# A change to a kernel

A Trainium2 kernel in Tile for eight cores. Each change is traced through the code before it is run; then its result is given, and at the end why.

## The inputs

From the reference program:

~~~python
kernel_name = 'mk_xattn_ffn_d1_seqx_r4_d0751e'
~~~

The reference program's inputs, by name, type and shape, before any split over the cores:

~~~text
x: bfloat16 [16, 256, 256]
ctx_1024: bfloat16 [16, 256, 256]
L0_ffn_gate_w: bfloat16 [8, 256]
L0_ffn_gate_b: bfloat16 [8]
L0_ffn_w1: bfloat16 [8, 1024, 256]
L0_ffn_b1: bfloat16 [8, 1024]
L0_ffn_w2: bfloat16 [8, 256, 1024]
L0_ffn_b2: bfloat16 [8, 256]
~~~

## The kernel

This version passes the check below.

~~~python
import math
import concourse.bass as bass
from concourse import mybir
from concourse.kernels.custom_comms.operand import get_peer_info
from concourse.libnrt import ArmIdentity, PhysicalAddress
bf = mybir.dt.bfloat16
f32 = mybir.dt.float32
f16 = mybir.dt.float16
i32 = mybir.dt.int32
u32 = mybir.dt.uint32
A = mybir.AluOpType
AF = mybir.ActivationFunctionType
AX = mybir.AxisListType
ET = mybir.EngineType
GROUPS = [list(range(8))]
MASK = -1.0e18
EPS = 1e-5
C = 32
ES = 128
XCENG = "VVVV"
RELU = "SSSSSSSS SSSSSSSS SSSSSSSS SSSSSSSS".split()
ORDER = """
LNa:1 LNa:0 LNb:1 LNb:0 LNa:2 LNs:1 XC:0 LNa:3 VT:2 QK:0,1 GCa: QK:0,3 LNs:0 LNb:2 QK:0,2 QKs:0,3 GCb: GCd: LNb:3 QK:0,0
LNs:3 XC:3 QKs:0,2 QK:3,3 QK:3,1 VT:3 QKs:0,0 VT:1 QKs:0,1 QK:3,0 VT:0 QK:3,2 QKs:3,3 LNs:2 MX:0 XC:2 EXp:0 QK:2,0
QKs:3,1 QK:2,1 QK:2,3 EXs:0 QKs:3,2 QKs:3,0 AV:0,2 AV:0,1 WT2p:0 AV:0,3 GCt: WT2p:1 MX:3 WT2s:0 DNa:0 EXp:3 AVs:0,3
AV:0,0 DNb:0 QK:2,2 EXs:3 AVs:0,2 GCc: WT2s:1 DNa:3 AV:3,1 AVs:0,0 AVs:0,1 AV:3,2 WBp: WT1p:1 X1a:0 DNb:3 QKs:2,3 X1b:0
WT1s:1 AV:3,3 R1t:0 QKs:2,1 AV:3,0 R1c:0 BNa:0 QKs:2,2 WBs: BNb:0 R1l:0 XC:1 RS:0 QK:1,0 QKs:2,0 QK:1,2 AVs:3,3 Z:0
R2a:0 MX:2 AVs:3,2 QK:1,3 AVs:3,1 EXp:2 QK:1,1 R2b:0 AVs:3,0 WT1p:0 R2c:0 EXs:2 R2d:0 X1a:3 QKs:1,3 R2e:0 WT1s:0 AV:2,2
AV:2,1 X1b:3 RK:0 QKs:1,1 R2f:0 QKs:1,0 R2g:0 R2h:0 R1t:3 AV:2,3 DP:0 QKs:1,2 BNa:3 DPc:0 AVs:2,3 AV:2,0 MX:1 R1c:3 DS:0
BNb:3 AVs:2,2 R2i:0 DNa:2 RS:3 PTm:0 EXp:1 DNb:2 AVs:2,0 NPC: AVs:2,1 EXs:1 R1l:3 X1a:2 AV:1,1 L1:0,0 PTs:0 R2a:3 L1:0,1
X1b:2 RL:0,0 L1:0,2 R2b:3 AV:1,3 RL:0,1 L1:0,3 Z:3 RL:0,2 L1:0,4 R2c:3 R2d:3 AVs:1,3 R2e:3 RL:0,4 DNa:1 RK:3 RL:0,3
L1:0,5 BNa:2 PTc:0 AVs:1,1 AV:1,2 RL:0,5 L1:0,6 R1t:2 DNb:1 BNb:2 R2f:3 RL:0,6 L1:0,7 R2g:3 AVs:1,2 R1c:2 R2h:3 R2i:3
RL:0,7 AV:1,0 DP:3 PTm:3 AVs:1,0 DPc:3 L2:0,1 X1a:1 PTs:3 X1b:1 DS:3 RS:2 R1l:2 BNa:1 Z:2 YC:0,1 R1t:1 L1:3,0 R2a:2
R1c:1 R2b:2 L1:3,1 R2c:2 R1l:1 R2d:2 PTc:3 RL:3,1 R2e:2 BNb:1 L1:3,2 RS:1 RK:2 L1:3,3 R2f:2 L2:0,0 RL:3,2 R2g:2 R2a:1
Z:1 R2i:2 RL:3,0 R2b:1 R2c:1 RL:3,3 R2h:2 R2d:1 L1:3,4 YC:0,0 DP:2 RL:3,4 L1:3,5 R2e:1 RT:0 DPc:2 RK:1 L1:3,6 R2f:1
RL:3,5 R2g:1 L1:3,7 DS:2 R2i:1 R2h:1 RL:3,6 PTm:1 CB:0 RL:3,7 DP:1 PTs:1 CBv:0 L1:2,0 DPc:1 L1:2,1 GA:0 L2:3,0 DS:1
RL:2,1 PTc:1 RL:2,0 L1:2,2 YC:3,0 L1:2,3 L1:2,4 L2:3,1 RL:2,4 RL:2,3 RL:2,2 PTm:2 L1:2,5 YC:3,1 PTs:2 L1:2,6 RL:2,5 RT:3
L1:2,7 PTc:2 RL:2,6 L1:1,0 RL:2,7 L1:1,1 RL:1,0 L1:1,2 RL:1,1 CB:3 RL:1,2 L1:1,3 CBv:3 L1:1,4 L1:1,5 GA:3 L2:2,0 RL:1,5
RL:1,4 RL:1,3 L1:1,6 YC:2,0 L1:1,7 RL:1,6 L2:2,1 RL:1,7 L2:1,0 YC:2,1 RT:2 L2:1,1 YC:1,0 YC:1,1 CB:2 CBv:2 RT:1 GA:2
CB:1 CBv:1 GA:1
"""
PHYS = {ArmIdentity(k, n=128).logical: k for k in range(128)}
def eight(mask, rank):
    bits = [b for b in range(16) if mask >> b & 1]
    bits = bits[-8:] if rank % 2 else bits[:8]
    return sum(1 << b for b in bits)
def input_shard_spec():
    s = ("core_a", "core_b", "hbm")
    return {"x": (s, None, None), "ctx_1024": (s, None, None)}
def kernel(tc, ins, outs):
    nc = tc.nc
    with (
        tc.sbuf_pool(name="cst", bufs=1) as cst,
        tc.sbuf_pool(name="wk", bufs=4) as wk,
        tc.psum_pool(name="pa", bufs=2) as pa,
        tc.psum_pool(name="pm", bufs=1) as pm,
        tc.psum_pool(name="pf", bufs=3) as pf,
        tc.psum_pool(name="py", bufs=2) as py,
    ):
        rcv = [cst.tile([128, 8, 2, C], bf, name=f"rcv{t}") for t in range(4)]
        yR = [cst.tile([128, 2, 256], bf, name=f"yR{t}") for t in range(4)]
        ev = [cst.tile([128, 8, 256], bf, name=f"ev{t}") for t in range(4)]
        shared = [t[:] for t in rcv + yR + ev]
        with (
            tc.collective(replica_groups=GROUPS, shared_outs=shared, sems=12) as cc,
            tc.manual_schedule(engines={ET.PE, ET.DVE, ET.Activation, ET.Pool, ET.SP}),
        ):
            body(tc, nc, ins, outs, cst, wk, pa, pm, pf, py, cc, rcv, yR, ev)
def body(tc, nc, ins, outs, cst, wk, pa, pm, pf, py, cc, rcv, yR, ev):
    V, G, S, T, Y = nc.vector, nc.gpsimd, nc.scalar, nc.tensor, nc.sync
    x_d = ins["x"].rearrange("a b d -> (a b) d").rearrange("(p j) d -> p j d", p=128)
    c_d = ins["ctx_1024"].rearrange("a b d -> (a b) d").rearrange("(p j) d -> p j d", p=128)
    w1_d, w2_d, b1_d, b2_d = (ins["L0_ffn_" + n] for n in ("w1", "w2", "b1", "b2"))
    gw_d, gb_d = ins["L0_ffn_gate_w"], ins["L0_ffn_gate_b"]
    out_d = outs[0].rearrange("a b d -> (a b) d").rearrange("(r p j) d -> p r j d", r=8, p=128)
    nc.scalar.preload_act_table_set("natural_log_exp_and_others")
    xs = cst.tile([128, 4, 256], bf, name="xs")
    cs = cst.tile([128, 4, 256], bf, name="cs")
    gw_n = cst.tile([8, 256], bf, name="gw_n")
    gb_b = cst.tile([128, 8], bf, name="gb_b")
    Y.dma_start(out=xs[:, 0:2], in_=x_d[:, 0:2])
    S.dma_start(out=cs[:, 0:2], in_=c_d[:, 0:2])
    Y.dma_start(out=gw_n[:], in_=gw_d[:, :])
    Y.dma_start(out=xs[:, 2:4], in_=x_d[:, 2:4])
    S.dma_start(out=cs[:, 2:4], in_=c_d[:, 2:4])
    Y.dma_start(out=gb_b[:], in_=gb_d[:].unsqueeze(0).to_broadcast([128, 8]))
    W1n = cst.tile([128, 8, 256], bf, name="W1n")
    W2n = cst.tile([128, 2, 1024], bf, name="W2n")
    b1n = cst.tile([8, 128], bf, name="b1n")
    b2n = cst.tile([128, 256], bf, name="b2n")
    pid = Y.partition_id()
    Y.dma_start(out=W1n[:], in_=w1_d[bass.ds(pid, 1), :, :].rearrange("a (c p) d -> p (a c) d", p=128))
    Y.dma_start(out=W2n[:], in_=w2_d[bass.ds(pid, 1), :, :].rearrange("a (c p) d -> p (a c) d", p=128))
    Y.dma_start(out=b1n[:], in_=b1_d[bass.ds(pid, 1), :].rearrange("a (c p) -> (a c) p", p=128))
    Y.dma_start(out=b2n[:], in_=b2_d[bass.ds(pid, 1), :].to_broadcast([128, 256]))
    idb = cst.tile([128, 128], bf, name="idb")
    msk = cst.tile([128, 16, 16], bf, name="msk")
    ones_b = cst.tile([128, 128], bf, name="ones_b")
    tri = cst.tile([128, 128], bf, name="tri")
    idh = cst.tile([128, 128], f16, name="idh")
    idf = cst.tile([128, 128], f32, name="idf")
    io8 = cst.tile([128, 8], f32, name="io8")
    ioS = cst.tile([128, 8, C], f16, name="ioS")
    eC = cst.tile([1, 8], bf, name="eC")
    zb = cst.tile([128, 512], bf, name="zb")
    epsc = cst.tile([128, 2], f32, name="epsc")
    pi = cst.tile([128, 2], i32, name="pi")
    pf_ = cst.tile([128, 2], f32, name="pf_")
    npc = cst.tile([128, 1], f32, name="npc")
    gb = cst.tile([128, 8], f32, name="gb")
    V.memset(epsc[:, 0:1], EPS)
    V.memset(epsc[:, 1:2], math.log(0.25))
    V.memset(zb[:], 0.0)
    V.memset(ones_b[:], 1.0)
    V.memset(msk[:], 0.0)
    G.affine_select(out=idb[:], in_=ones_b[:], pattern=[[-1, 128]], compare_op=A.is_equal, fill=0.0,
                    base=0, channel_multiplier=1)
    G.affine_select(out=msk[:], in_=msk[:], pattern=[[1, 16], [-1, 16]], compare_op=A.is_ge, fill=MASK,
                    base=0, channel_multiplier=0)
    G.affine_select(out=tri[:], in_=ones_b[:], pattern=[[1, 128]], compare_op=A.is_ge, fill=0.0,
                    base=0, channel_multiplier=-1)
    G.iota(io8[:], [[1, 8]], base=0, channel_multiplier=0, allow_small_or_imprecise_dtypes=True)
    G.iota(eC[:], [[ES, 8]], base=0, channel_multiplier=0, allow_small_or_imprecise_dtypes=True)
    G.iota(pi[:, 0:1], [[1, 1]], base=0, channel_multiplier=1)
    G.iota(ioS[:], [[ES, 8], [1, C]], base=1, channel_multiplier=0, allow_small_or_imprecise_dtypes=True)
    V.tensor_copy(out=idf[:], in_=idb[:])
    V.tensor_copy(out=idh[:], in_=idb[:])
    small = pm.tile([128, 512], f32, name="small")
    def warm(n):
        w = pf.tile([128, 512], f32, tag="f", name="warm")
        for _ in range(n):
            T.matmul(w[:], idb[:], zb[:], start=True, stop=True)
    gT = cst.tile([128, 2, 8], f32, name="gT")
    gwf = cst.tile([8, 256], f32, name="gwf")
    gsum = cst.tile([8, 2], f32, name="gsum")
    gwc = cst.tile([8, 256], f32, name="gwc")
    def GCa():
        S.activation(out=gwf[:], in_=gw_n[:], func=AF.Identity, accum_out=gsum[:, 0:1])
    def GCb():
        S.mul(gsum[:, 1:2], gsum[:, 0:1], -1.0 / 256)
    def GCd():
        S.activation(out=gwc[:], in_=gwf[:], func=AF.Identity, bias=gsum[:, 1:2])
    def GCt():
        for dc in range(2):
            T.transpose(small[:, 480 + dc * 8:488 + dc * 8], gwc[:, dc * 128:dc * 128 + 128], idf[0:8, 0:8])
    def GCc():
        S.copy(out=gT[:].rearrange("p a b -> p (a b)"), in_=small[:, 480:496])
    def NPC():
        V.tensor_scalar(out=pi[:, 1:2], in0=pi[:, 0:1], scalar1=4, scalar2=None, op0=A.arith_shift_right)
        V.tensor_copy(out=pf_[:], in_=pi[:])
        V.tensor_scalar(out=npc[:], in0=pf_[:, 1:2], scalar1=float(16 - ES), scalar2=pf_[:, 0:1], op0=A.mult, op1=A.subtract)
        V.tensor_scalar(out=npc[:], in0=npc[:], scalar1=-1.0, scalar2=None, op0=A.add)
    vt = cst.tile([128, 4, 16, 16], bf, name="vt")
    xc = cst.tile([128, 4, 256], bf, name="xc")
    QB = [(4 * b, 4 * b + 4, 4 * b + 4) for b in range(4)]
    XCE = [{"V": V, "G": G}[c] for c in XCENG]
    class H:
        pass
    st = [H() for _ in range(4)]
    def new(t, name, shape, dt):
        a = wk.tile(shape, dt, tag=name, name=name)
        setattr(st[t], name, a)
        return a
    def LNa(t):
        V.bn_stats(out=new(t, "bs", [128, 6], f32)[:], in_=xs[:, t, :])
    def LNb(t):
        V.bn_aggr(out=new(t, "mv", [128, 2], f32)[:], in_=st[t].bs[:])
    def XC(t):
        XCE[t].tensor_scalar(out=xc[:, t], in0=xs[:, t], scalar1=st[t].mv[:, 0:1], scalar2=None, op0=A.subtract)
    def LNs(t):
        lv = new(t, "lv", [128, 1], f32)
        rq = new(t, "rq", [128, 1], f32)
        S.activation(out=lv[:], in_=st[t].mv[:, 1:2], func=AF.Ln, bias=epsc[:, 0:1])
        S.activation(out=rq[:], in_=lv[:], func=AF.Exp, scale=-0.5, bias=epsc[:, 1:2])
    def VT(t):
        S.copy(out=vt[:, t].rearrange("p d k -> p k d"), in_=cs[:, t, :].rearrange("p (k d) -> p k d", d=16))
    def QK(t, b):
        q0, q1, nk = QB[b]
        p = new(t, f"pq{b}", [128, 4, nk, 16], bf)
        qv = xc[:, t, :].rearrange("p (q d) -> p q d", d=16)
        kv = cs[:, t, :].rearrange("p (k d) -> p k d", d=16)
        (G if b == 1 else V).tensor_tensor(
            out=p[:], in0=qv[:, q0:q1, :].unsqueeze(2).to_broadcast([128, 4, nk, 16]),
            in1=kv[:, 0:nk, :].unsqueeze(1).to_broadcast([128, 4, nk, 16]), op=A.mult)
    def QKs(t, b):
        q0, q1, nk = QB[b]
        if b == 3:
            st[t].sp = pa.tile([128, 512], f32, tag="a", name="sp")[:, 0:256]
            T.matmul(st[t].sp, idb[:], msk[:].rearrange("p q k -> p (q k)"), start=True, stop=True)
        sv = st[t].sp.rearrange("p (q k) -> p q k", k=16)
        for d in range(16):
            T.matmul(sv[:, q0:q1, 0:nk], idb[:], getattr(st[t], f"pq{b}")[:, :, :, d], start=False, stop=d == 15, skip_group_check=True)
    def MX(t):
        ngm = new(t, "ngm", [128, 16], bf)
        V.tensor_reduce(out=ngm[:], in_=st[t].sp.rearrange("p (q k) -> p q k", k=16), axis=AX.X, op=A.max, negate=True)
    def EXp(t):
        T.matmul(st[t].sp.rearrange("p (q k) -> p q k", k=16), idb[:], st[t].ngm[:].unsqueeze(2).to_broadcast([128, 16, 16]),
                 start=False, stop=True, skip_group_check=True)
    def EXs(t):
        E = new(t, "E", [128, 16, 16], bf)
        S.activation(out=E[:].rearrange("p q k -> p (q k)"), in_=st[t].sp, func=AF.Exp, scale=st[t].rq[:])
    def DNa(t):
        V.tensor_reduce(out=new(t, "dn", [128, 16], f32)[:], in_=st[t].E[:], axis=AX.X, op=A.add)
    def DNb(t):
        V.reciprocal(out=new(t, "ri", [128, 16], f32)[:], in_=st[t].dn[:])
    def AV(t, b):
        q0, q1, nk = QB[b]
        p = new(t, f"pv{b}", [128, 4, 16, nk], bf)
        (G if b == 1 else V).tensor_tensor(
            out=p[:], in0=st[t].E[:, q0:q1, 0:nk].unsqueeze(2).to_broadcast([128, 4, 16, nk]),
            in1=vt[:, t, :, 0:nk].unsqueeze(1).to_broadcast([128, 4, 16, nk]), op=A.mult)
    def AVs(t, b):
        q0, q1, nk = QB[b]
        if b == 3:
            st[t].op = pa.tile([128, 512], f32, tag="a", name="op")[:, 0:256]
        ov = st[t].op.rearrange("p (q d) -> p q d", d=16)
        for k in range(nk):
            T.matmul(ov[:, q0:q1, :], idb[:], getattr(st[t], f"pv{b}")[:, :, :, k], start=b == 3 and k == 0, stop=k == nk - 1,
                     skip_group_check=True)
    x1 = [cst.tile([128, 256], f32, name=f"x1_{t}") for t in range(4)]
    def X1a(t):
        on = new(t, "on", [128, 256], f32)
        V.tensor_tensor(out=on[:].rearrange("p (q d) -> p q d", d=16), in0=st[t].op.rearrange("p (q d) -> p q d", d=16),
                        in1=st[t].ri[:].unsqueeze(2).to_broadcast([128, 16, 16]), op=A.mult)
    def X1b(t):
        V.tensor_tensor(out=x1[t][:], in0=st[t].on[:], in1=xs[:, t], op=A.add)
    def R1t(t):
        st[t].xt = pf.tile([128, 512], f32, tag="f", name="xt")
        for dc in range(2):
            T.transpose(st[t].xt[:, dc * 128:dc * 128 + 128], x1[t][:, dc * 128:dc * 128 + 128], idf[:])
    def R1c(t):
        x1T = new(t, "x1T", [128, 2, 128], f32)
        S.copy(out=x1T[:].rearrange("p a b -> p (a b)"), in_=st[t].xt[:, 0:256])
    def R1l(t):
        for dc in range(2):
            T.matmul(small[:, 64 + 8 * t:72 + 8 * t], st[t].x1T[:, dc, :], gT[:, dc, :], start=dc == 0, stop=dc == 1)
    def BNa(t):
        V.bn_stats(out=new(t, "bs2", [128, 6], f32)[:], in_=x1[t][:])
    def BNb(t):
        V.bn_aggr(out=new(t, "mv2", [128, 2], f32)[:], in_=st[t].bs2[:])
    def RS(t):
        lv = new(t, "lv2", [128, 1], f32)
        r = new(t, "r2", [128, 1], f32)
        S.activation(out=lv[:], in_=st[t].mv2[:, 1:2], func=AF.Ln, bias=epsc[:, 0:1])
        S.activation(out=r[:], in_=lv[:], func=AF.Exp, scale=-0.5)
    def R2a(t):
        V.scalar_tensor_tensor(out=new(t, "l1", [128, 8], f32)[:], in0=small[:, 64 + 8 * t:72 + 8 * t], scalar=st[t].r2[:], in1=gb[:],
                               op0=A.mult, op1=A.add)
    def R2b(t):
        V.max(out=new(t, "mx", [128, 8], f32)[:], in_=st[t].l1[:])
    def R2c(t):
        V.max_index(out=new(t, "ix", [128, 8], u32)[:], in_max=st[t].mx[:], in_values=st[t].l1[:])
    def R2d(t):
        V.tensor_copy(out=new(t, "ixf", [128, 1], f32)[:], in_=st[t].ix[:, 0:1])
    def R2e(t):
        V.tensor_scalar(out=new(t, "oh", [128, 8], bf)[:], in0=io8[:], scalar1=st[t].ixf[:], scalar2=None, op0=A.is_equal)
    def RK(t):
        rk = small[:, 96 + 8 * t:104 + 8 * t]
        T.matmul(rk, ones_b[0:1, :], eC[:], start=True, stop=True)
        T.matmul(rk, tri[:], st[t].oh[:], start=False, stop=True, skip_group_check=True)
    def R2f(t):
        V.tensor_tensor(out=new(t, "jr", [128, 8], f32)[:], in0=small[:, 96 + 8 * t:104 + 8 * t], in1=st[t].oh[:], op=A.mult)
    def R2g(t):
        V.tensor_reduce(out=new(t, "sl", [128, 1], f32)[:], in_=st[t].jr[:], axis=AX.X, op=A.add)
    def R2h(t):
        V.tensor_scalar(out=new(t, "pmx", [128, 8 * C], bf)[:], in0=ioS[:].rearrange("p e c -> p (e c)"), scalar1=st[t].sl[:],
                        scalar2=None, op0=A.is_equal)
    def R2i(t):
        V.tensor_copy(out=new(t, "s16", [128, 1], f16)[:], in_=st[t].sl[:])
    def Z(t):
        z = new(t, "z", [128, 256], bf)
        G.tensor_scalar(out=z[:], in0=x1[t][:], scalar1=st[t].mv2[:, 0:1], scalar2=st[t].r2[:], op0=A.subtract, op1=A.mult)
    def DP(t):
        st[t].xp = pf.tile([128, 512], f32, tag="f", name="xp")
        for dc in range(2):
            T.matmul(st[t].xp[:, dc * 256:dc * 256 + 256], st[t].z[:, dc * 128:dc * 128 + 128], st[t].pmx[:], start=True, stop=True)
    def DPc(t):
        snd = new(t, "snd", [128, 8, 2, C], bf)
        S.copy(out=snd[:].rearrange("p e a c -> p a e c"), in_=st[t].xp[:].rearrange("p (a e c) -> p a e c", a=2, c=C))
    def DS(t):
        inc = cc.remote_dma_broadcast_einops(rcv[t][:].rearrange("p r a c -> p r (a c)"), st[t].snd[:].rearrange("p s a c -> p s (a c)"),
                                             remote_sem=cc.sems[t], rearrange="R p S f -> S p R f")
        cc.wait_inc(cc.sems[t], inc, acquire=[rcv[t][:]])
    PT = [cst.tile([128, 2, 128], bf, name=f"PT{t}") for t in range(4)]
    def PTm(t):
        st[t].sr = pf.tile([128, 512], f32, tag="f", name="sr")
        T.matmul(st[t].sr[:, 0:128], st[t].s16[:].to_broadcast([128, 128]), idh[:], start=True, stop=True)
    def PTs(t):
        S.activation(out=new(t, "srw", [128, 128], f16)[:], in_=st[t].sr[:, 0:128], func=AF.Identity, bias=npc[:, 0:1])
    def PTc(t):
        for b in range(2):
            G.tensor_scalar(out=PT[t][:, b, :], in0=st[t].srw[:], scalar1=16.0 * b, scalar2=None, op0=A.is_equal)
    w1T = cst.tile([128, 2, 1024], bf, name="w1T")
    w2T = cst.tile([128, 8, 256], bf, name="w2T")
    b1T = cst.tile([128, 8], f32, name="b1T")
    pws = {}
    def WT1p(dc):
        pw = pws["1", dc] = pf.tile([128, 8, 128], bf, tag="f", name="pw")
        for hc in range(8):
            T.transpose(pw[:, hc, :], W1n[:, hc, dc * 128:dc * 128 + 128], idb[:])
    def WT1s(dc):
        S.copy(out=w1T[:, dc, :], in_=pws["1", dc][:].rearrange("p a b -> p (a b)"))
    def WT2p(q):
        pw = pws["2", q] = pf.tile([128, 4, 2, 128], bf, tag="f", name="pw2")
        for hc in range(4):
            for dc in range(2):
                T.transpose(pw[:, hc, dc, :], W2n[:, dc, (4 * q + hc) * 128:(4 * q + hc) * 128 + 128], idb[:])
    def WT2s(q):
        S.copy(out=w2T[:, 4 * q:4 * q + 4, :].rearrange("p a b -> p (a b)"), in_=pws["2", q][:].rearrange("p a b c -> p (a b c)"))
    def WBp():
        pws["b"] = pf.tile([128, 1024], bf, tag="f", name="pb")
        T.transpose(pws["b"][:, 0:8], b1n[:], idb[0:8, 0:8])
    def WBs():
        S.copy(out=b1T[:], in_=pws["b"][:, 0:8])
    def L1(t, hc):
        hp = st[t].__dict__.setdefault("hp", {})
        hp[hc] = pf.tile([128, 512], f32, tag="f", name="hp")[:, 0:256]
        for dc in range(2):
            mv = rcv[t][:, :, dc, :].rearrange("p r (b c) -> p b r c", c=16)
            T.matmul(hp[hc], w1T[:, dc, hc * 128:hc * 128 + 128], mv, start=dc == 0, stop=dc == 1)
    def RL(t, hc):
        if not hasattr(st[t], "hT"):
            new(t, "hT", [128, 8, 256], bf)
        hT, hp = st[t].hT, st[t].hp[hc]
        if RELU[t][hc] == "S":
            S.activation(out=hT[:, hc, :], in_=hp, func=AF.Relu, bias=b1T[:, hc:hc + 1])
        else:
            V.tensor_scalar(out=hT[:, hc, :], in0=hp, scalar1=b1T[:, hc:hc + 1], scalar2=0.0, op0=A.add, op1=A.max)
    def L2(t, b):
        yp = st[t].__dict__.setdefault("yp", {})
        yp[b] = py.tile([128, 512], f32, tag="y", name="yp")[:, 0:256]
        for hc in range(8):
            T.matmul(yp[b], st[t].hT[:, hc, b * 128:b * 128 + 128], w2T[:, hc, :], start=hc == 0, stop=hc == 7)
    def YC(t, b):
        if not hasattr(st[t], "yS"):
            new(t, "yS", [128, 2, 256], bf)
        V.tensor_tensor(out=st[t].yS[:, b, :], in0=st[t].yp[b], in1=b2n[:], op=A.add)
    def RT(t):
        sem = cc.sems[4 + t]
        inc = cc.remote_dma_broadcast_einops(yR[t][:], st[t].yS[:], remote_sem=sem, rearrange="R (S c) b f -> S (R c) b f")
        cc.wait_inc(sem, inc, acquire=[yR[t][:]])
    def CB(t):
        fp = st[t].fp = py.tile([128, 512], f32, tag="y", name="fp")[:, 0:256]
        for b in range(2):
            T.matmul(fp, PT[t][:, b, :], yR[t][:, b, :], start=b == 0, stop=b == 1)
    def CBv(t):
        V.tensor_tensor(out=new(t, "mine", [128, 256], bf)[:], in0=st[t].fp, in1=x1[t][:], op=A.add)
    def GA(t):
        sem = cc.sems[8 + t]
        for arm in tc.SwitchCoreId([ET.Pool], n=128):
            rank = arm.logical % 8
            dst = PhysicalAddress.from_phys(PHYS[arm.logical - rank])
            info = get_peer_info(arm.pa, dst)
            cc.remote_dma(ev[t][:, rank, :], st[t].mine[:], remote_sem=sem, pid=info.peer_pid,
                          routing_id=info.peer_routing_id, dma_engine_mask=eight(info.peer_dma_mask, rank))
            if rank == 0:
                cc.wait_inc(sem, 64, acquire=[ev[t][:]])
        with tc.If(pid == 0):
            Y.dma_start(out=out_d[:, :, t, :], in_=ev[t][:])
    fns = dict(locals())
    warm(7)
    G.tensor_copy(out=gb[:], in_=gb_b[:])
    for name in ORDER.split():
        fn, args = name.split(":")
        fns[fn](*map(int, filter(None, args.split(","))))
~~~

## The check

Each version is built for the chip and then run in the instruction-level simulator with its race detector on. The run must end, and the outputs must be finite and agree with the reference within bounds. A version can fail by a data race, a semaphore race, a deadlock, NaN or inf, wrong values, a read of memory that it has not written, or a refusal by the build. The simulator fills memory that was never written with NaN and refuses most reads of bytes that still belong to an earlier tile. Tile gives a tile its slot at its first write; tiles of one tag take their slots in the order in which the code first writes them, while other ready work may be reordered; a deadlock over slots is found when the kernel is built.

## Change 1, to the kernel above

~~~diff
--- before.py
+++ after.py
@@ -20,24 +20,24 @@
 XCENG = "VVVV"
 RELU = "SSSSSSSS SSSSSSSS SSSSSSSS SSSSSSSS".split()
 ORDER = """
-LNa:1 LNa:0 LNb:1 LNb:0 LNa:2 LNs:1 XC:0 LNa:3 VT:2 QK:0,1 GCa: QK:0,3 LNs:0 LNb:2 QK:0,2 QKs:0,3 GCb: GCd: LNb:3 QK:0,0
-LNs:3 XC:3 QKs:0,2 QK:3,3 QK:3,1 VT:3 QKs:0,0 VT:1 QKs:0,1 QK:3,0 VT:0 QK:3,2 QKs:3,3 LNs:2 MX:0 XC:2 EXp:0 QK:2,0
-QKs:3,1 QK:2,1 QK:2,3 EXs:0 QKs:3,2 QKs:3,0 AV:0,2 AV:0,1 WT2p:0 AV:0,3 GCt: WT2p:1 MX:3 WT2s:0 DNa:0 EXp:3 AVs:0,3
-AV:0,0 DNb:0 QK:2,2 EXs:3 AVs:0,2 GCc: WT2s:1 DNa:3 AV:3,1 AVs:0,0 AVs:0,1 AV:3,2 WBp: WT1p:1 X1a:0 DNb:3 QKs:2,3 X1b:0
-WT1s:1 AV:3,3 R1t:0 QKs:2,1 AV:3,0 R1c:0 BNa:0 QKs:2,2 WBs: BNb:0 R1l:0 XC:1 RS:0 QK:1,0 QKs:2,0 QK:1,2 AVs:3,3 Z:0
-R2a:0 MX:2 AVs:3,2 QK:1,3 AVs:3,1 EXp:2 QK:1,1 R2b:0 AVs:3,0 WT1p:0 R2c:0 EXs:2 R2d:0 X1a:3 QKs:1,3 R2e:0 WT1s:0 AV:2,2
-AV:2,1 X1b:3 RK:0 QKs:1,1 R2f:0 QKs:1,0 R2g:0 R2h:0 R1t:3 AV:2,3 DP:0 QKs:1,2 BNa:3 DPc:0 AVs:2,3 AV:2,0 MX:1 R1c:3 DS:0
-BNb:3 AVs:2,2 R2i:0 DNa:2 RS:3 PTm:0 EXp:1 DNb:2 AVs:2,0 NPC: AVs:2,1 EXs:1 R1l:3 X1a:2 AV:1,1 L1:0,0 PTs:0 R2a:3 L1:0,1
-X1b:2 RL:0,0 L1:0,2 R2b:3 AV:1,3 RL:0,1 L1:0,3 Z:3 RL:0,2 L1:0,4 R2c:3 R2d:3 AVs:1,3 R2e:3 RL:0,4 DNa:1 RK:3 RL:0,3
-L1:0,5 BNa:2 PTc:0 AVs:1,1 AV:1,2 RL:0,5 L1:0,6 R1t:2 DNb:1 BNb:2 R2f:3 RL:0,6 L1:0,7 R2g:3 AVs:1,2 R1c:2 R2h:3 R2i:3
-RL:0,7 AV:1,0 DP:3 PTm:3 AVs:1,0 DPc:3 L2:0,1 X1a:1 PTs:3 X1b:1 DS:3 RS:2 R1l:2 BNa:1 Z:2 YC:0,1 R1t:1 L1:3,0 R2a:2
-R1c:1 R2b:2 L1:3,1 R2c:2 R1l:1 R2d:2 PTc:3 RL:3,1 R2e:2 BNb:1 L1:3,2 RS:1 RK:2 L1:3,3 R2f:2 L2:0,0 RL:3,2 R2g:2 R2a:1
-Z:1 R2i:2 RL:3,0 R2b:1 R2c:1 RL:3,3 R2h:2 R2d:1 L1:3,4 YC:0,0 DP:2 RL:3,4 L1:3,5 R2e:1 RT:0 DPc:2 RK:1 L1:3,6 R2f:1
-RL:3,5 R2g:1 L1:3,7 DS:2 R2i:1 R2h:1 RL:3,6 PTm:1 CB:0 RL:3,7 DP:1 PTs:1 CBv:0 L1:2,0 DPc:1 L1:2,1 GA:0 L2:3,0 DS:1
-RL:2,1 PTc:1 RL:2,0 L1:2,2 YC:3,0 L1:2,3 L1:2,4 L2:3,1 RL:2,4 RL:2,3 RL:2,2 PTm:2 L1:2,5 YC:3,1 PTs:2 L1:2,6 RL:2,5 RT:3
-L1:2,7 PTc:2 RL:2,6 L1:1,0 RL:2,7 L1:1,1 RL:1,0 L1:1,2 RL:1,1 CB:3 RL:1,2 L1:1,3 CBv:3 L1:1,4 L1:1,5 GA:3 L2:2,0 RL:1,5
-RL:1,4 RL:1,3 L1:1,6 YC:2,0 L1:1,7 RL:1,6 L2:2,1 RL:1,7 L2:1,0 YC:2,1 RT:2 L2:1,1 YC:1,0 YC:1,1 CB:2 CBv:2 RT:1 GA:2
-CB:1 CBv:1 GA:1
+PZ:0 PZ:2 PZ:3 PZ:1 LNa:1 LNa:0 LNb:1 LNb:0 XC:1 XC:0 GCa: QK:0,3 QK:0,1 VT:3 GCb: QK:0,0 GCd: QKs:0,3 QK:0,2 LNs:0
+QK:1,1 LNa:2 GCt: QKs:0,2 VT:2 QK:1,3 GCc: VT:1 QKs:0,1 QK:1,2 LNs:1 QKs:1,3 LNb:2 VT:0 MX:0 LNs:2 QK:1,0 EXp:0 XC:2
+QKs:1,2 QK:2,3 EXs:0 QKs:1,1 AV:0,1 AV:0,0 WT1p:0 AV:0,2 WT2p:1 AV:0,3 WT1s:0 QK:2,1 DNa:0 AVs:0,3 QK:2,0 WT2s:1 MX:1
+AVs:0,2 QK:2,2 AVs:0,0 AVs:0,1 DNb:0 LNa:3 WBp: EXp:1 X1a:0 WT2p:0 WBs: EXs:1 LNb:3 X1b:0 WT1p:1 AV:1,1 XC:3 BNa:0 R1t:0
+QK:3,2 QKs:2,3 R1c:0 BNb:0 AV:1,3 QK:3,1 R1l:0 RS:0 QKs:2,1 AV:1,2 WT1s:1 R2a:0 AVs:1,3 Z:0 QK:3,0 AV:1,0 LNs:3 R2b:0
+AVs:1,2 DNa:1 WT2s:0 R2c:0 AVs:1,1 DNb:1 R2d:0 AVs:1,0 R2e:0 QKs:2,2 X1a:1 RK:0 R2f:0 X1b:1 R2g:0 MX:2 R1t:1 R2h:0 R2i:0
+R1c:1 QK:3,3 DP:0 PTm:0 R1l:1 DPc:0 BNa:1 EXp:2 QKs:3,3 BNb:1 NPC: EXs:2 DS:0 RS:1 QKs:3,2 AV:2,1 AV:2,2 PTs:0 QKs:3,1
+R2a:1 AV:2,0 R2b:1 L1:0,0 R2c:1 MX:3 Z:1 L1:0,1 RL:0,0 R2d:1 AV:2,3 L1:0,2 RL:0,1 EXp:3 L1:0,3 RL:0,2 R2e:1 DNa:2 L1:0,4
+PTc:0 EXs:3 RK:1 AVs:2,3 RL:0,4 R2f:1 R2g:1 L1:0,5 R2h:1 AV:3,1 AVs:2,2 AV:3,3 RL:0,5 DP:1 RL:0,3 AV:3,2 AVs:2,1 DPc:1
+L1:0,6 DNb:2 DNa:3 AVs:2,0 L1:0,7 RL:0,6 AVs:3,3 DS:1 DNb:3 R2i:1 X1a:2 RL:0,7 AV:3,0 PTm:1 AVs:3,1 X1b:2 PTs:1 AVs:3,2
+BNa:2 PTc:1 AVs:3,0 R1t:2 X1a:3 L1:1,0 R1c:2 L1:1,1 X1b:3 RL:1,0 R1l:2 BNb:2 BNa:3 RS:2 R1t:3 BNb:3 L1:1,2 RS:3 L2:0,0
+R2a:2 Z:2 R2b:2 R1c:3 R2c:2 RL:1,2 R2d:2 R2e:2 RL:1,1 L1:1,3 Z:3 YC:0,0 RK:2 R1l:3 RL:1,3 R2f:2 R2g:2 L1:1,4 R2h:2
+L1:1,5 R2a:3 RL:1,4 DP:2 R2b:3 RL:1,5 R2c:3 R2i:2 L1:1,6 R2d:3 R2e:3 L1:1,7 RL:1,6 RK:3 L2:0,1 DPc:2 R2f:3 FBa: R2g:3
+RL:1,7 R2h:3 DS:2 R2i:3 PTm:2 DP:3 YC:0,1 PTs:2 FBb: L2:1,1 DPc:3 FBc: RT:0 PTc:2 L1:2,0 YC:1,1 PTm:3 L1:2,1 DS:3 PTs:3
+FB: RL:2,1 PTc:3 L1:2,2 RL:2,0 CB:0 RL:2,2 L1:2,3 CBv:0 L1:2,4 L2:1,0 GA:0 RL:2,4 RL:2,3 L1:2,5 YC:1,0 L1:2,6 RL:2,5
+L1:2,7 RT:1 RL:2,6 L1:3,0 RL:2,7 L1:3,1 RL:3,0 L1:3,2 RL:3,1 CB:1 RL:3,2 L1:3,3 CBv:1 L1:3,4 L1:3,5 GA:1 L2:2,0 RL:3,5
+RL:3,4 RL:3,3 L1:3,6 YC:2,0 L1:3,7 RL:3,6 L2:2,1 RL:3,7 L2:3,1 YC:2,1 RT:2 L2:3,0 YC:3,1 YC:3,0 CB:2 CBv:2 RT:3 GA:2
+CB:3 CBv:3 GA:3
 """
 PHYS = {ArmIdentity(k, n=128).logical: k for k in range(128)}
 def eight(mask, rank):
@@ -107,6 +107,10 @@
     pi = cst.tile([128, 2], i32, name="pi")
     pf_ = cst.tile([128, 2], f32, name="pf_")
     npc = cst.tile([128, 1], f32, name="npc")
+    thr = cst.tile([128, 8], f32, name="thr")
+    jra = cst.tile([128, 4, 8], f32, name="jra")
+    ovo = cst.tile([128, 4, 8], bf, name="ovo")
+    fbi = cst.tile([1, 1], i32, name="fbi")
     gb = cst.tile([128, 8], f32, name="gb")
     V.memset(epsc[:, 0:1], EPS)
     V.memset(epsc[:, 1:2], math.log(0.25))
@@ -121,6 +125,7 @@
                     base=0, channel_multiplier=-1)
     G.iota(io8[:], [[1, 8]], base=0, channel_multiplier=0, allow_small_or_imprecise_dtypes=True)
     G.iota(eC[:], [[ES, 8]], base=0, channel_multiplier=0, allow_small_or_imprecise_dtypes=True)
+    G.iota(thr[:], [[ES, 8]], base=C, channel_multiplier=0, allow_small_or_imprecise_dtypes=True)
     G.iota(pi[:, 0:1], [[1, 1]], base=0, channel_multiplier=1)
     G.iota(ioS[:], [[ES, 8], [1, C]], base=1, channel_multiplier=0, allow_small_or_imprecise_dtypes=True)
     V.tensor_copy(out=idf[:], in_=idb[:])
@@ -174,22 +179,33 @@
         S.activation(out=rq[:], in_=lv[:], func=AF.Exp, scale=-0.5, bias=epsc[:, 1:2])
     def VT(t):
         S.copy(out=vt[:, t].rearrange("p d k -> p k d"), in_=cs[:, t, :].rearrange("p (k d) -> p k d", d=16))
+    pq01 = [cst.tile([128, 8, 8, 16], bf, name=f"pq01_{t}") for t in range(4)]
+    def PZ(t):
+        V.memset(pq01[t][:, 0:4, 4:8, :], 0.0)
     def QK(t, b):
         q0, q1, nk = QB[b]
-        p = new(t, f"pq{b}", [128, 4, nk, 16], bf)
+        p = new(t, f"pq{b}", [128, 4, nk, 16], bf)[:] if b > 1 else pq01[t][:, q0:q1, 0:nk, :]
         qv = xc[:, t, :].rearrange("p (q d) -> p q d", d=16)
         kv = cs[:, t, :].rearrange("p (k d) -> p k d", d=16)
         (G if b == 1 else V).tensor_tensor(
-            out=p[:], in0=qv[:, q0:q1, :].unsqueeze(2).to_broadcast([128, 4, nk, 16]),
+            out=p, in0=qv[:, q0:q1, :].unsqueeze(2).to_broadcast([128, 4, nk, 16]),
             in1=kv[:, 0:nk, :].unsqueeze(1).to_broadcast([128, 4, nk, 16]), op=A.mult)
+    def pqt(t, b):
+        return pq01[t] if b == 1 else getattr(st[t], f"pq{b}")
+    def PQ(t, b):
+        n = {1: [128, 8, 8, 8], 2: [128, 4, 12, 8], 3: [128, 4, 16, 8]}[b]
+        p = pqt(t, b)
+        V.tensor_tensor(out=new(t, f"pr{b}", n, bf)[:], in0=p[:, :, :, 0:8], in1=p[:, :, :, 8:16], op=A.add)
     def QKs(t, b):
-        q0, q1, nk = QB[b]
+        q0, q1, nk = QB[b] if b > 1 else (0, 8, 8)
         if b == 3:
             st[t].sp = pa.tile([128, 512], f32, tag="a", name="sp")[:, 0:256]
             T.matmul(st[t].sp, idb[:], msk[:].rearrange("p q k -> p (q k)"), start=True, stop=True)
         sv = st[t].sp.rearrange("p (q k) -> p q k", k=16)
-        for d in range(16):
-            T.matmul(sv[:, q0:q1, 0:nk], idb[:], getattr(st[t], f"pq{b}")[:, :, :, d], start=False, stop=d == 15, skip_group_check=True)
+        half = hasattr(st[t], f"pr{b}")
+        src, n = (getattr(st[t], f"pr{b}"), 8) if half else (pqt(t, b), 16)
+        for d in range(n):
+            T.matmul(sv[:, q0:q1, 0:nk], idb[:], src[:, :, :, d], start=False, stop=d == n - 1, skip_group_check=True)
     def MX(t):
         ngm = new(t, "ngm", [128, 16], bf)
         V.tensor_reduce(out=ngm[:], in_=st[t].sp.rearrange("p (q k) -> p q k", k=16), axis=AX.X, op=A.max, negate=True)
@@ -209,13 +225,19 @@
         (G if b == 1 else V).tensor_tensor(
             out=p[:], in0=st[t].E[:, q0:q1, 0:nk].unsqueeze(2).to_broadcast([128, 4, 16, nk]),
             in1=vt[:, t, :, 0:nk].unsqueeze(1).to_broadcast([128, 4, 16, nk]), op=A.mult)
+    def PV(t, b):
+        q0, q1, nk = QB[b]
+        p = getattr(st[t], f"pv{b}")
+        V.tensor_tensor(out=new(t, f"ps{b}", [128, 4, 16, nk // 2], bf)[:], in0=p[:, :, :, 0:nk // 2], in1=p[:, :, :, nk // 2:nk], op=A.add)
     def AVs(t, b):
         q0, q1, nk = QB[b]
+        half = hasattr(st[t], f"ps{b}")
+        src, nk = (getattr(st[t], f"ps{b}"), nk // 2) if half else (getattr(st[t], f"pv{b}"), nk)
         if b == 3:
             st[t].op = pa.tile([128, 512], f32, tag="a", name="op")[:, 0:256]
         ov = st[t].op.rearrange("p (q d) -> p q d", d=16)
         for k in range(nk):
-            T.matmul(ov[:, q0:q1, :], idb[:], getattr(st[t], f"pv{b}")[:, :, :, k], start=b == 3 and k == 0, stop=k == nk - 1,
+            T.matmul(ov[:, q0:q1, :], idb[:], src[:, :, :, k], start=b == 3 and k == 0, stop=k == nk - 1,
                      skip_group_check=True)
     x1 = [cst.tile([128, 256], f32, name=f"x1_{t}") for t in range(4)]
     def X1a(t):
@@ -259,9 +281,9 @@
         T.matmul(rk, ones_b[0:1, :], eC[:], start=True, stop=True)
         T.matmul(rk, tri[:], st[t].oh[:], start=False, stop=True, skip_group_check=True)
     def R2f(t):
-        V.tensor_tensor(out=new(t, "jr", [128, 8], f32)[:], in0=small[:, 96 + 8 * t:104 + 8 * t], in1=st[t].oh[:], op=A.mult)
+        V.tensor_tensor(out=jra[:, t, :], in0=small[:, 96 + 8 * t:104 + 8 * t], in1=st[t].oh[:], op=A.mult)
     def R2g(t):
-        V.tensor_reduce(out=new(t, "sl", [128, 1], f32)[:], in_=st[t].jr[:], axis=AX.X, op=A.add)
+        V.tensor_reduce(out=new(t, "sl", [128, 1], f32)[:], in_=jra[:, t, :], axis=AX.X, op=A.add)
     def R2h(t):
         V.tensor_scalar(out=new(t, "pmx", [128, 8 * C], bf)[:], in0=ioS[:].rearrange("p e c -> p (e c)"), scalar1=st[t].sl[:],
                         scalar2=None, op0=A.is_equal)
@@ -290,6 +312,57 @@
     def PTc(t):
         for b in range(2):
             G.tensor_scalar(out=PT[t][:, b, :], in0=st[t].srw[:], scalar1=16.0 * b, scalar2=None, op0=A.is_equal)
+    def FBa():
+        V.tensor_tensor(out=ovo[:], in0=jra[:], in1=thr[:].unsqueeze(1).to_broadcast([128, 4, 8]), op=A.is_gt)
+    def FBb():
+        T.matmul(small[0:1, 128:160], ones_b[:, 0:1], ovo[:].rearrange("p t e -> p (t e)"), start=True, stop=True)
+    def FBc():
+        with nc.allow_low_precision(reason="a count up to 512"):
+            V.tensor_reduce(out=fbi[:], in_=small[0:1, 128:160], axis=AX.X, op=A.add)
+    zT = cst.tile([128, 2, 512], bf, name="fzT")
+    uT = cst.tile([128, 2, 1024], bf, name="fuT")
+    vT = cst.tile([128, 8, 256], bf, name="fvT")
+    fhT = cst.tile([128, 8, 512], bf, name="fhT")
+    cT = cst.tile([128, 8], f32, name="fcT")
+    b2e = cst.tile([128, 256], bf, name="fb2")
+    fy = cst.tile([128, 256], f32, name="fy")
+    fof = cst.tile([128, 1], f32, name="fof")
+    def FB():
+        n = nc.values_load(fbi[0:1, 0:1], engines=(ET.PE, ET.Activation, ET.DVE, ET.SP), min_val=0, max_val=512)
+        with tc.If(n > 0):
+            p = small
+            for dc in range(2):
+                for t in range(4):
+                    T.matmul(p[:, t * 128:t * 128 + 128], st[t].z[:, dc * 128:dc * 128 + 128], idb[:], start=True, stop=True)
+                S.copy(out=zT[:, dc, :], in_=p[:])
+            for e in range(8):
+                Y.dma_start(out=W1n[:], in_=w1_d[e].rearrange("(c p) d -> p c d", p=128))
+                Y.dma_start(out=W2n[:], in_=w2_d[e].rearrange("(c p) d -> p c d", p=128))
+                Y.dma_start(out=b1n[:], in_=b1_d[e].rearrange("(c p) -> c p", p=128))
+                Y.dma_start(out=b2e[:], in_=b2_d[e:e + 1, :].to_broadcast([128, 256]))
+                T.matmul(p[:, 0:8], b1n[:], idb[0:8, 0:8], start=True, stop=True)
+                S.copy(out=cT[:], in_=p[:, 0:8])
+                for dc in range(2):
+                    for g in range(2):
+                        for hc in range(4):
+                            T.matmul(p[:, hc * 128:hc * 128 + 128], W1n[:, 4 * g + hc, dc * 128:dc * 128 + 128], idb[:], start=True, stop=True)
+                        S.copy(out=uT[:, dc, 512 * g:512 * g + 512], in_=p[:])
+                for g in range(4):
+                    for hc in range(2):
+                        for dc in range(2):
+                            k = 2 * g + hc
+                            T.matmul(p[:, (2 * hc + dc) * 128:(2 * hc + dc) * 128 + 128], W2n[:, dc, k * 128:k * 128 + 128], idb[:], start=True, stop=True)
+                    S.copy(out=vT[:, 2 * g:2 * g + 2, :].rearrange("p a b -> p (a b)"), in_=p[:])
+                for hc in range(8):
+                    for dc in range(2):
+                        T.matmul(p[:], uT[:, dc, hc * 128:hc * 128 + 128], zT[:, dc, :], start=dc == 0, stop=dc == 1)
+                    S.activation(out=fhT[:, hc, :], in_=p[:], func=AF.Relu, bias=cT[:, hc:hc + 1])
+                for t in range(4):
+                    for hc in range(8):
+                        T.matmul(p[:, 0:256], fhT[:, hc, t * 128:t * 128 + 128], vT[:, hc, :], start=hc == 0, stop=hc == 7)
+                    V.tensor_tensor(out=fy[:], in0=p[:, 0:256], in1=b2e[:], op=A.add)
+                    V.tensor_copy(out=fof[:], in_=ovo[:, t, e:e + 1])
+                    V.scalar_tensor_tensor(out=x1[t][:], in0=fy[:], scalar=fof[:], in1=x1[t][:], op0=A.mult, op1=A.add)
     w1T = cst.tile([128, 2, 1024], bf, name="w1T")
     w2T = cst.tile([128, 8, 256], bf, name="w2T")
     b1T = cst.tile([128, 8], f32, name="b1T")
~~~

### Trace

1. The hunks in order.
- `ORDER` is rewritten: `PZ`, `FBa`, `FBb`, `FBc` and `FB` are new, every `QKs:t,0` is gone, and the tile order is now 0, 1, 2, 3. It touches tags "a" (2 banks), "f" (3) and "y" (2).
- New constants are `thr` [128,8], `jra` [128,4,8], `ovo` [128,4,8] bf16 and `fbi` [1,1] i32, plus an iota for `thr`.
- `pq0`/`pq1` become a persistent `pq01[t]` [128,8,8,16] with a memset corner. `PQ` is defined. `QKs(t,1)` covers an 8x8 block.
- `PV` is defined, and `AVs` selects its source.
- `R2f`/`R2g` use `jra`.
- `FBa`, `FBb`, `FBc` and `FB` are an overflow count and a conditional dense path using `small`, `W1n`, `W2n`, `b1n`, `x1` and new SBUF tiles.

2. Who writes `pq01[t]`? `PZ` writes rows 0:4, k 4:8. `QK(t,0)` has (q0,q1,nk) = (0,4,4) and writes rows 0:4, k 0:4. `QK(t,1)` has (4,8,8) and writes rows 4:8, k 0:8. The three boxes tile 8x8 exactly and share no byte, so Pool and DVE writes do not overlap. Both QKs precede `QKs:t,1` in every tile: `QK:0,0`/`QK:0,1`; `QK:1,1`/`QK:1,0`; `QK:2,1`/`QK:2,0`; `QK:3,1`/`QK:3,0`. No unwritten bytes are read.

3. Does the 8x8 matmul give the same scores? Rows 0:4, k 4:8 add zeros onto `MASK`; the other cells receive the same 16 products. The mask matmul with `start=True` covers all 256 columns, so the later `start=False` writes accumulate, as the Trainium skill's PSUM page describes. `QKs:t,3` comes first for t = 0, 1, 2 and 3, so `st[t].sp` exists. `MX:t` follows blocks 3, 2 and 1 in each tile (`QKs:2,3`, `2,1`, `2,2`, then `MX:2`). The scores are unchanged.

4. Are the patterns legal? The out of `QK(t,0)` has steps 128, 16, 1, which is three free dims at most, and the inputs keep their three. The moving operand `src[:, :, :, d]` is 8x8, the shape of `sv[:, 0:8, 0:8]`. `PQ` and `PV` never appear in `ORDER`, so both `hasattr` tests are false and the loop counts stay 16 and nk. Closed.

5. Tag "a": the tiles are first written as sp0, sp1, op0, sp2, op1, sp3, op2, op3. op0 follows `EXs:0`. sp2 follows `EXs:1`. op1 follows `X1a:0`. Is sp3 a trap, since `QKs:3,3` precedes `EXs:2`? op1's last reader `X1a:1` is already earlier, so one bank is free. Even a wait for sp2's bank needs only `EXs:2`, whose producer `EXp:2` precedes `QKs:3,3` on PE. op2 follows `EXs:2` and `EXs:3`; op3 follows `EXs:3`. No cycle.

6. Tag "f": warm, pw(1,0), pw2(1), pb, pw2(0), pw(1,1), xt0, xt1, xp0, sr0, then the hp tiles. pb needs warm; pw2(0) needs `WT1s:0`; pw(1,1) needs `WT2s:1`; xt0 needs `WBs`; xt1 needs `R1c:0`; xp0 needs `WT1s:1`. All come earlier. The middle place is `RL:0,5 DP:1 RL:0,3`: hp3 is unread, but hp4 and hp5 are read, so two slots are free. `RL:0,3` needs only the earlier `L1:0,3`, so strict rotation also progresses. At `L1:1,2` the live tiles are hp(1,1), xt3 and hp(1,2), and `RL:1,2`, `RL:1,1` precede `L1:1,3`. At `L1:2,1` the live ones are hp(2,0), sr3 and hp(2,1), with `PTs:3` next. No cycle.

7. Tag "y": `L2:2,1`, then `L2:3,1` before `YC:2,1`. yp(2,0) is already read by `YC:2,0`, so two slots suffice. `L2:3,0` follows `YC:2,1`; `CB:2` follows `YC:3,1` and `YC:3,0`. Closed.

8. Do producers still precede consumers elsewhere? `XC:2` precedes `QK:2,3`, and `XC:3` precedes `QK:3,2`. `LNs:3` precedes `EXs:3`. `NPC` precedes `PTs:0`. `R2i:t` precedes `PTm:t`. `RS:t` precedes `R2a:t` and `Z:t`. `AVs:t,3` leads its group, so its `start` clears the bank first. All eight `RL:0` entries precede `L2:0,0`. `RT:1` follows `YC:1,1` and `YC:1,0`, and `CB:1` follows that. Every core runs the same order with dependencies pointing backwards, so a receive can always be met.

9. `jra`: `R2f:0..3` write four separate rows; `R2g` reads its own row; `FBa` follows `R2f:3`. All 32 columns are written. `thr[e]` = 32 + 128e, and the selected value is 128e + count, so `ovo` is 1 only for count > 32. Unselected entries are 0 and stay below the threshold. These are exactly the tokens `ioS` (1..32) drops.

10. `FBb` writes `small[0:1,128:160]` with `start=True`. The Trainium skill's PSUM page says this clears bits over the whole bank in that quadrant. Is a group open? `RK:3` and `R1l:3` finished their pairs earlier on PE, so none is. `FBc` is a DVE reduce from PSUM to int32 under `allow_low_precision`; at most 512, so exact. The order `FBb`, `FBc`, `FB` gives `fbi` its write before `values_load`.

11. The branch: its instructions are on PE, ACT, DVE and SP, the four engines named in `values_load`. It overwrites all of `small`: is any column still wanted? `R2a:3`, `R2f:3` and `FBc` are the last readers, and they are earlier. `W1n`, `W2n` and `b1n` were last read by the WT and WB steps. The four z tiles fit `bufs=4`. The bank is reused by one engine after another on the same tile, which Tile orders. `x1[t]` is updated in place at identical addresses, and `CBv:0` comes later.

12. Branch values: `W1n` block times identity gives [d, hidden]; `W2n` block gives [hidden, d] at column (2hc+dc)*128, matching `vT`. Multiplying by `fof` adds only dropped tokens. With no overflow n = 0 and nothing runs. With one, a missing contribution is added once: PT cannot match count > 32, since `srw` is then neither 0 nor 16 in any lane (count at most 128).

13. Space: `pq01` is 8192 bytes against 6144 removed. FB adds about 2048 + 4096 + 4096 + 8192 + 512 + 1024, near 20 KiB. The other tiles come to roughly 150 KiB, so about 172 KiB of about 208. PSUM pools remain 2+1+3+2 = 8 banks.

14. Weighing: no fault was found. The riskiest new access is the four-engine conditional that rewrites `small` and `x1`; the placement of `FB:` after `R2f:3`, `FBc:` and `PTs:3` and before `CBv:0` closes it for data, and how the builder joins the untaken branch is not printed. The riskiest unconditional read is the 8x8 block, closed by `V.memset(pq01[t][:, 0:4, 4:8, :], 0.0)`. The forecast is a pass.

Verdict before the run: it passes the check (chance of passing: 83 in 100).

### Result

The version passed the check.

## Why change 1 passed

A near version deadlocked:

~~~text
concourse.bass_interp.DeadlockException: Deadlock detected!
Tile fz_1104 (needed by I-1098, BassTileConditionalBlock from kernel.py::324) is waiting for a slot of tag 'f' of pool 'pf' (bufs=3); only 2 of that tag's slots are held (by hp_1071, hp_1078), but this control-flow block can't start until as many are free as its body uses.
If the tiles on a line above must be live at the same time, raise bufs= for their tag or give some of them another tag.
Core 0, ins I-2205, InstActivation from kernel.py::402 deadlocked waiting for instruction I-1098, BassTileConditionalBlock from kernel.py::324 to start in instruction I-2205
[cut]
~~~

From that version to this one:

~~~diff
--- before.py
+++ after.py
@@ -320,51 +320,48 @@
         with nc.allow_low_precision(reason="a count up to 512"):
             V.tensor_reduce(out=fbi[:], in_=small[0:1, 128:160], axis=AX.X, op=A.add)
+    zT = cst.tile([128, 2, 512], bf, name="fzT")
+    uT = cst.tile([128, 2, 1024], bf, name="fuT")
+    vT = cst.tile([128, 8, 256], bf, name="fvT")
+    fhT = cst.tile([128, 8, 512], bf, name="fhT")
+    cT = cst.tile([128, 8], f32, name="fcT")
+    b2e = cst.tile([128, 256], bf, name="fb2")
+    fy = cst.tile([128, 256], f32, name="fy")
+    fof = cst.tile([128, 1], f32, name="fof")
     def FB():
         n = nc.values_load(fbi[0:1, 0:1], engines=(ET.PE, ET.Activation, ET.DVE, ET.SP), min_val=0, max_val=512)
         with tc.If(n > 0):
-            zT = cst.tile([128, 2, 512], bf, name="fzT")
-            uT = cst.tile([128, 2, 1024], bf, name="fuT")
-            vT = cst.tile([128, 8, 256], bf, name="fvT")
-            hT = cst.tile([128, 8, 512], bf, name="fhT")
-            cT = cst.tile([128, 8], f32, name="fcT")
+            p = small
             for dc in range(2):
-                p = pf.tile([128, 1024], bf, tag="f", name="fz")
                 for t in range(4):
-                    T.transpose(p[:, t * 128:t * 128 + 128], st[t].z[:, dc * 128:dc * 128 + 128], idb[:])
-                S.copy(out=zT[:, dc, :], in_=p[:, 0:512])
+                    T.matmul(p[:, t * 128:t * 128 + 128], st[t].z[:, dc * 128:dc * 128 + 128], idb[:], start=True, stop=True)
+                S.copy(out=zT[:, dc, :], in_=p[:])
             for e in range(8):
                 Y.dma_start(out=W1n[:], in_=w1_d[e].rearrange("(c p) d -> p c d", p=128))
                 Y.dma_start(out=W2n[:], in_=w2_d[e].rearrange("(c p) d -> p c d", p=128))
                 Y.dma_start(out=b1n[:], in_=b1_d[e].rearrange("(c p) -> c p", p=128))
-                b2e = wk.tile([128, 256], bf, tag="b2e", name="b2e")
                 Y.dma_start(out=b2e[:], in_=b2_d[e:e + 1, :].to_broadcast([128, 256]))
-                p = pf.tile([128, 1024], bf, tag="f", name="fb")
-                T.transpose(p[:, 0:8], b1n[:], idb[0:8, 0:8])
+                T.matmul(p[:, 0:8], b1n[:], idb[0:8, 0:8], start=True, stop=True)
                 S.copy(out=cT[:], in_=p[:, 0:8])
                 for dc in range(2):
-                    p = pf.tile([128, 8, 128], bf, tag="f", name="fw")
-                    for hc in range(8):
-                        T.transpose(p[:, hc, :], W1n[:, hc, dc * 128:dc * 128 + 128], idb[:])
-                    S.copy(out=uT[:, dc, :], in_=p[:].rearrange("p a b -> p (a b)"))
-                for q in range(2):
-                    p = pf.tile([128, 4, 2, 128], bf, tag="f", name="fw")
-                    for hc in range(4):
+                    for g in range(2):
+                        for hc in range(4):
+                            T.matmul(p[:, hc * 128:hc * 128 + 128], W1n[:, 4 * g + hc, dc * 128:dc * 128 + 128], idb[:], start=True, stop=True)
+                        S.copy(out=uT[:, dc, 512 * g:512 * g + 512], in_=p[:])
+                for g in range(4):
+                    for hc in range(2):
                         for dc in range(2):
-                            T.transpose(p[:, hc, dc, :], W2n[:, dc, (4 * q + hc) * 128:(4 * q + hc) * 128 + 128], idb[:])
-                    S.copy(out=vT[:, 4 * q:4 * q + 4, :].rearrange("p a b -> p (a b)"), in_=p[:].rearrange("p a b c -> p (a b c)"))
+                            k = 2 * g + hc
+                            T.matmul(p[:, (2 * hc + dc) * 128:(2 * hc + dc) * 128 + 128], W2n[:, dc, k * 128:k * 128 + 128], idb[:], start=True, stop=True)
+                    S.copy(out=vT[:, 2 * g:2 * g + 2, :].rearrange("p a b -> p (a b)"), in_=p[:])
                 for hc in range(8):
-                    p = pf.tile([128, 512], f32, tag="f", name="fh")
                     for dc in range(2):
                         T.matmul(p[:], uT[:, dc, hc * 128:hc * 128 + 128], zT[:, dc, :], start=dc == 0, stop=dc == 1)
-                    S.activation(out=hT[:, hc, :], in_=p[:], func=AF.Relu, bias=cT[:, hc:hc + 1])
+                    S.activation(out=fhT[:, hc, :], in_=p[:], func=AF.Relu, bias=cT[:, hc:hc + 1])
                 for t in range(4):
-                    p = pf.tile([128, 512], f32, tag="f", name="fy")
                     for hc in range(8):
-                        T.matmul(p[:, 0:256], hT[:, hc, t * 128:t * 128 + 128], vT[:, hc, :], start=hc == 0, stop=hc == 7)
-                    y = wk.tile([128, 256], f32, tag="fyb", name="fyb")
-                    V.tensor_tensor(out=y[:], in0=p[:, 0:256], in1=b2e[:], op=A.add)
-                    of = wk.tile([128, 1], f32, tag="fof", name="fof")
-                    V.tensor_copy(out=of[:], in_=ovo[:, t, e:e + 1])
-                    V.scalar_tensor_tensor(out=x1[t][:], in0=y[:], scalar=of[:], in1=x1[t][:], op0=A.mult, op1=A.add)
+                        T.matmul(p[:, 0:256], fhT[:, hc, t * 128:t * 128 + 128], vT[:, hc, :], start=hc == 0, stop=hc == 7)
+                    V.tensor_tensor(out=fy[:], in0=p[:, 0:256], in1=b2e[:], op=A.add)
+                    V.tensor_copy(out=fof[:], in_=ovo[:, t, e:e + 1])
+                    V.scalar_tensor_tensor(out=x1[t][:], in0=fy[:], scalar=fof[:], in1=x1[t][:], op0=A.mult, op1=A.add)
     w1T = cst.tile([128, 2, 1024], bf, name="w1T")
     w2T = cst.tile([128, 8, 256], bf, name="w2T")
~~~

The place most likely to break is `FB:`, because it opens `tc.If(n > 0)` while tag "f" is partly occupied. In `ORDER`, `L1:2,0` and `L1:2,1` come before `FB:`, and their readers `RL:2,1` and `RL:2,0` come after it. Two of the three "f" slots are therefore held when the block is reached.

The deciding rule comes from the message: a control-flow block cannot start until as many slots of a tag are free as its body uses for tiles that do not hold one yet.

The near version took `pf.tile(..., tag="f", name="fz")`, then the `fb`, `fw`, `fh` and `fy` tiles, inside the body. Its block waited for slots held by `hp_1071` and `hp_1078`, likely the hp tiles of `L1:2,0` and `L1:2,1`. The blocked `InstActivation`, likely one of those two RELU reads, waited for the block to start. Neither could move.

Here `p = small` keeps the body off tag "f". `small` comes from `pm`, a pool with nothing else in it. The staging tiles each have their own `cst` name, so no slot is contested. Reusing `small` is safe because `R2a:3`, `R2f:3` and `FBc:` are earlier. As that bank is f32, plain matmuls by `idb` replace the bf16-output transposes.

On a chip. No chip run of this version is shown, and a pass in the simulator leaves that open.

The trace in hindsight. Steps 6 and 11 came nearest to deciding it. Step 6 correctly lists hp(2,0), sr3 and hp(2,1) as live at `L1:2,1`, with `PTs:3` next, which leaves exactly the two hp tiles held at `FB:`. Step 11 places the whole body on `small`. The trace never joined the two: it did not ask how many rotating slots the conditional body needs at its start, and step 14 left the joining of the branch as unprinted. The pass settles that the block can start. Step 13's 150 KiB is an estimate and runs high: a recount of the tiles other than `pq01` and those of `FB` gives near 139 KiB, which leaves a somewhat wider margin. Whether any run took the branch is not shown.

To carry over. When a `tc.If` block is added in the middle of a schedule, count the slots of each rotating tag that its body uses for tiles that do not hold one yet against those still held there, especially by tiles whose readers come after the block.
